# A change to a kernel

A Trainium2 kernel in raw Bass. Each change is traced through the code before it is run; then its result is given, and at the end why.

## The inputs

From the reference program:

~~~python
kernel_name = 'mk_rec_standalone_d1_rec_r8_67ad18'
~~~

The reference program's inputs, by name, type and shape:

~~~text
r_coords: float32 [2048, 10, 2]
r_region_idx: int32 [2048, 10]
r_poi_idx: int32 [2048, 10]
r_car_idx: int32 [2048]
r_week_idx: int32 [2048]
r_time_idx: int32 [2048]
L0_rec_region_tbl: float32 [1250, 8]
L0_rec_poi_tbl: float32 [64, 4]
L0_rec_car_tbl: float32 [62500, 16]
L0_rec_week_tbl: float32 [7, 3]
L0_rec_time_tbl: float32 [1440, 8]
L0_rec_W_rp: float32 [12, 32]
L0_rec_b_rp: float32 [32]
L0_rec_W_co: float32 [2, 8]
L0_rec_b_co: float32 [8]
L0_rec_conv_w: float32 [3, 40, 32]
L0_rec_conv_b: float32 [32]
L0_rec_Wih0: float32 [1024, 59]
L0_rec_Whh0: float32 [1024, 256]
L0_rec_bih0: float32 [1024]
L0_rec_bhh0: float32 [1024]
L0_rec_Wih1: float32 [1024, 256]
L0_rec_Whh1: float32 [1024, 256]
L0_rec_bih1: float32 [1024]
L0_rec_bhh1: float32 [1024]
L0_rec_W1: float32 [256, 512]
L0_rec_b1: float32 [512]
L0_rec_W2: float32 [512, 1024]
L0_rec_b2: float32 [1024]
L0_rec_W3: float32 [1024, 512]
L0_rec_b3: float32 [512]
~~~

## The kernel

This version passes the check below. Parts that the changes do not touch are left out, as marked.

~~~python
from contextlib import ExitStack
import concourse.bass as bass
from concourse import mybir
F32 = mybir.dt.float32
F32R = mybir.dt.float32r
F16 = mybir.dt.float16
BF16 = mybir.dt.bfloat16
I32 = mybir.dt.int32
ALU = mybir.AluOpType
ACT = mybir.ActivationFunctionType
AX = mybir.AxisListType
P = 128
NCOL = 512
GATE_I, GATE_F, GATE_G, GATE_O = range(4)
GATE_ORDER = (GATE_I, GATE_G, GATE_F, GATE_O)
HI, LO = 0, 1
DMA = 16
EXP_ONE = 1 << 23
EXP_MASK = 0x7F800000
EXP_LEAST = 121 * EXP_ONE
SCALE_FROM = (127 + 14 + 127) * EXP_ONE
UNSCALE_BY = 14 * EXP_ONE
class Cell:
    def __init__(self, layer, t, counts, bank0, before, slots=None, first=False, last=False, batch=None,
                 x_part=None):
        self.layer, self.t, self.first, self.last = layer, t, first, last
        self.batch, self.x_part = batch, x_part
        self.left = None
        self.leaves = False
        self.opens_f = layer == 0 and isinstance(t, int) and t == 1
        self.tile, self.half, self.rec, self.split = counts
        self.bank0 = bank0
        self.before = before
        self.read_slot, self.write_slot = slots if slots else ((t + 1) % 2, t % 2)
        self.gates = [g for g in GATE_ORDER if not (first and g == GATE_F)]
    def place(self, j, g):
        return j * len(self.gates) + self.gates.index(g)
    def bank(self, j, g):
        return (self.bank0 + self.place(j, g)) % 4
def stages(eng, nbatch, steps):
# ... lines 41 to 43 left out
    class Base:
        def __init__(self, n):
            self.batch = n
            reg = (lambda v: v) if isinstance(n, int) else snap
            self.tiles, self.halves, self.recs = reg(n * tiles), reg(n * halves), reg(n * (halves - 2))
        def tile(self, t):
            return self.tiles + (8 * t - 2 if t else 0)
        def counts(self, layer, t):
            rec = self.recs + (2 * t - 2 if t else 0)
            return self.tile(t), self.halves + 2 * t, rec, (self.halves if layer == 0 else self.recs) + 2 * t
    def cell(base, layer, t, bank0, before):
        x_part = {(0, 0): 0, (0, 1): 1, (1, 0): 2}.get((layer, t))
        return "cell", Cell(layer, t, base.counts(layer, t), bank0, before, first=(t == 0),
                            last=(layer == 1 and t == last_t), batch=base.batch, x_part=x_part)
    def body(n, following):
        base = Base(n)
        bank = 14 % 4
        yield cell(base, 1, 0, bank, (0, base.tile(2)))
        bank = (bank + 6) % 4
        with eng.Fori(0, steps - 4) as u:
# ... lines 64 to 67 left out
            yield "cell", Cell(0, t, (tile + 8, half + 2, rec + 2, half + 2), bank, (1, tile), slots=(odd, even))
            yield "cell", Cell(1, None, (tile, half, rec, rec + 2), bank, (0, tile + 16), slots=(even, odd))
        yield cell(base, 0, last_t - 1, bank, (1, base.tile(last_t - 2)))
        if following:
            yield "turn", n + 1, 0
            yield "turn", n + 1, 1
            yield "turn_emb", n + 1
        yield cell(base, 1, last_t - 2, bank, (0, base.tile(last_t)))
        yield cell(base, 0, last_t, bank, (1, base.tile(last_t - 1)))
# ... lines 77 to 82 left out
        before = (0, base.tiles + tiles)
        if following:
            yield "emb_gates", n + 1, 1
            after = Base(n + 1)
            opening = cell(after, 0, 0, bank, (1, base.tile(last_t)))
            opening[1].left = upper[1]
            yield opening
            bank = (bank + 6) % 4
            before = (0, after.tile(1))
            yield "emb_gates", n + 1, 2
            yield "conv", n + 1, 1
            yield cell(base, 1, last_t, bank, before)
            yield cell(after, 0, 1, bank, (1, base.tiles + tiles))
        else:
            yield cell(base, 1, last_t, bank, (1, base.tile(last_t)))
        yield "head", n
    assert tiles * 2 % 4 == 0
    base = Base(0)
    yield ("w1",)
    yield ("wx",)
    yield "parts", 0
    yield ("band",)
    yield "w12", 0
    yield ("poi",)
    yield "w12", 1
    yield ("scales",)
    yield "parts", 1
    yield "turn", 0, 0
    yield "conv", 0, 0
    yield "turn_emb", 0
    yield "parts", 2
    yield "emb_gates", 0, 0
    yield "head_weights", 0
    yield "emb_gates", 0, 1
    yield cell(base, 0, 0, 0, None)
    yield "turn", 0, 1
    yield "head_weights", 1
    yield "emb_gates", 0, 2
    yield "conv", 0, 1
    yield "head_weights", 2
    yield cell(base, 0, 1, 6 % 4, (0, base.tile(1)))
    yield ("set_up_done",)
    with eng.Fori(0, nbatch - 1) as n:
        yield from body(n, True)
    yield from body(nbatch - 1, False)
def build(nc, d):
    B, T, _ = d["r_coords"].shape
    REG, D_REG = d["region_tbl"].shape
    POI, D_POI = d["poi_tbl"].shape
    CAR, D_CAR = d["car_tbl"].shape
    WEEK, D_WEEK = d["week_tbl"].shape
    TIME, D_TIME = d["time_tbl"].shape
    D_RP = d["W_rp"].shape[1]
    D_CO = d["W_co"].shape[1]
    TAPS, D_NV, D_CONV = d["conv_w"].shape
    D_FEAT = D_REG + D_POI + 2
    D_EMB = D_CAR + D_WEEK + D_TIME
    D_X = D_CONV + D_EMB
    GATES, H = d["Whh0"].shape
    HK = H // P
    M = GATES // P
    D1, D2, D3 = d["W1"].shape[1], d["W2"].shape[1], d["W3"].shape[1]
    STEPS = T - TAPS + 1
    NB = B // NCOL
    GR = NCOL // P
    TT = P // D_CONV
    CH = STEPS // TT
    WIN = (TT + TAPS - 1)
    KF = WIN * D_FEAT
    Q = 32
    assert HK == 2 and M == 8 and CH == 2 and D_RP + D_CO == D_NV and D_CONV == Q and D_EMB <= Q
    assert POI & (POI - 1) == 0
    with ExitStack() as ctx:
        def sb(name, shape, dt, stack=ctx):
            return stack.enter_context(nc.sbuf_tensor(name, shape, dt))
        def sem(name):
            return ctx.enter_context(nc.semaphore(name))
# ... lines 160 to 162 left out
        idx_wrap = sb("idx_wrap", [P, NB * GR, T], F32)
# ... lines 164 to 166 left out
        emb = sb("emb", [P, GR, 4, Q], F32)
        feat_t = sb("feat_t", [KF, CH, NCOL], F32)
        relu_part = sb("relu_part", [P, NCOL], F32)
        neg_part = sb("neg_part", [P, NCOL], F32)
        tanh_part = sb("tanh_part", [P, NCOL], F32)
        conv_hi = sb("conv_hi", [P, CH, NCOL], F32R)
        conv_lo = sb("conv_lo", [P, CH, NCOL], F32R)
        emb_tanh = sb("emb_tanh", [P, NCOL], F32)
        emb_in = sb("emb_in", [P, NCOL], F32R)
        wx = sb("wx", [3 * Q, GATES], F32R)
        we = sb("we", [P, GATES], F32R)
# ... lines 178 to 181 left out
        conv_bias = sb("conv_bias", [P, 1], F32)
        gate_bias = sb("gate_bias", [P, 2, M], F32)
        unscale = sb("unscale", [P, 2, M], F32)
        ident = sb("ident", [P, P], F32)
        ident16 = sb("ident16", [P, P], F16)
        before_first = sb("before_first", [P, 1], F32)
        with ExitStack() as early:
            poi_all = sb("poi_all", [POI, NCOL * T], I32, early)
            poi_hot = sb("poi_hot", [POI, NCOL * T], BF16, early)
        x_in = sb("x_in", [3 * Q, STEPS, NCOL], F32R)
        emb_gates = sb("emb_gates", [P, M, NCOL], F32)
        with ExitStack() as setup:
            w1_nat = sb("w1_nat", [P, HK, D1], F32, setup)
# ... lines 195 to 198 left out
            PAD = (WIN - 1) * D_FEAT
# ... lines 200 to 204 left out
            poi_tbl = sb("poi_tbl", [POI, D_POI], F32, setup)
            poi_rest = sb("poi_rest", [POI, 2, D_POI], F32, setup)
            poi_part = sb("poi_part", [POI, 3, D_POI], BF16, setup)
            poi_number = sb("poi_number", [POI, 1], F32, setup)
            b2_col = sb("b2_col", [P, D2 // P], F32, setup)
            w_part = sb("w_part", [P, 2, M, H], F16, setup)
            w_nat.extend(sb(f"w_nat{i}", [P, M, H], F32, setup) for i in (1, 2))
            w3 = sb("w3", [P, D2 // P, D3], F32, setup)
            w12_t = sb("w12_t", [P, D2 // P, H + 1], F32, setup)
            b3_row = sb("b3_row", [P, D3], F32, setup)
            bias_in = sb("bias_in", [P, 2, 2, M], F32, setup)
            row_max = sb("row_max", [P, 3, M], F32, setup)
            exp_bits = sb("exp_bits", [P, 2, M], I32, setup)
            row_scale = sb("row_scale", [P, 2, M], F32, setup)
        gates, cell_c, tanh_c, h_part = [], [], [], []
        for layer in range(2):
            gates.append(sb(f"gates{layer}", [P, HK, 4, NCOL], F32))
            cell_c.append(sb(f"cell_c{layer}", [P, HK, NCOL], F32))
            tanh_c.append(sb(f"tanh_c{layer}", [P, HK, NCOL], F32))
            h_part.append(sb(f"h_part{layer}", [P, 2, 2, HK, NCOL], F16))
            if layer == 0:
                h_full = sb("h_full", [P, HK, NCOL], F32)
                ig = sb("ig", [P, HK, NCOL], F32)
        h_last = sb("h_last", [P, 2, HK, NCOL], F32R)
        y = sb("y", [P, GR, D3], F32)
        acc = ctx.enter_context(nc.psum_tensor("acc", [P, 4, NCOL], F32))
        aux = ctx.enter_context(nc.psum_tensor("aux", [P, 4, NCOL], F32))
        idx_in = {k: sem(f"{k}_in") for k in idx_raw}
        coords_in = sem("coords_in")
        poi_all_in, poi_tbl_in = sem("poi_all_in"), sem("poi_tbl_in")
        w_in = [sem(f"w_in{i}") for i in range(3)]
        wx_in = sem("wx_in")
        bias_loaded = sem("bias_loaded")
        proj_in = sem("proj_in")
        w1_in, w2_in, w3_in = sem("w1_in"), sem("w2_in"), sem("w3_in")
# ... lines 240 to 243 left out
        idx_step, idx_ready = sem("idx_step"), sem("idx_ready")
        number_ready = sem("number_ready")
        poi_step, poi_hot_ready, poi_acc, poi_put = sem("poi_step"), sem("poi_hot_ready"), sem("poi_acc"), sem("poi_put")
        coords_put = sem("coords_put")
        emb_copied = sem("emb_copied")
        prep = sem("prep")
        bias_ready = sem("bias_ready")
        wx_scaled, scaled = sem("wx_scaled"), sem("scaled")
        part_hi, part_lo = sem("part_hi"), sem("part_lo")
# ... lines 253 to 262 left out
        conv_acc = sem("conv_acc")
        relu_done, neg_done, tanh_done = sem("relu_done"), sem("neg_done"), sem("tanh_done")
        elu_step, conv_hi_put, conv_lo_put = sem("elu_step"), sem("conv_hi_put"), sem("conv_lo_put")
        x_put = [sem("x0_put"), sem("x1_put"), sem("x2_put")]
        def both(name):
            return [sem(f"{name}{layer}") for layer in range(2)]
        gate_acc, gate_act = both("gate_acc"), both("gate_act")
        gate_sum = sem("gate_sum")
        ig_done, fc_done, c_done, tanh_c_done = both("ig_done"), both("fc_done"), both("c_done"), both("tanh_c_done")
        h_full_done, h_hi_done, h_done = both("h_full_done"), both("h_hi_done"), both("h_done")
        last_step = sem("last_step")
        y_acc, y_put, y_out = sem("y_acc"), sem("y_put"), sem("y_out")
        ahead = 2
        TABLES_FIRST, TABLES = 1, 2
        OWN_STEPS = (WIN, T - WIN)
        tables = {"region": d["region_tbl"], "poi": d["poi_tbl"], "car": d["car_tbl"],
                  "week": d["week_tbl"], "time": d["time_tbl"]}
        EMB_PARTS = [[(j, g, i) for i, g in enumerate((GATE_I, GATE_G, GATE_O))] for j in range(HK)]
        EMB_PARTS.append([(j, GATE_F, 2 * j) for j in range(HK)])
        EMB_BEFORE = (0, 3, 6)
        PART_BANKS = ((0, 1, 2, 3), (1, 2, 1, 2), (0, 1, 0, 1))
        W12_TILES = (range(D2 // P // 2), range(D2 // P // 2, D2 // P))
        HEAD_BANKS = (acc[:, 3, :], aux[:, 3, :], aux[:, 0, :])
        acc_read = (gate_sum, gate_act[1])
        X_DMAS = (3 * DMA, 3 * (TT - 1) * DMA, 3 * TT * DMA)
        def is_first(n):
            return isinstance(n, int) and n == 0
        def rows_count(n, c):
            return (n * TABLES + TABLES_FIRST) * GR * OWN_STEPS[c] * DMA
        block = ctx.enter_context(nc.Block())
        @block.sync
        def _(sp):
            def load(out, src, loaded):
                sp.dma_start(out, src, allow_slow_non_contiguous=True).then_inc(loaded, DMA)
            def load_rows(k):
                load(idx_raw[k][:, :, :].rearrange("p (n g) t -> p n g t", g=GR),
                     d[f"r_{k}_idx"].rearrange("(n p g) t -> p n g t", p=P, g=GR), idx_in[k])
            load_rows("region")
            load(w_nat[0][:, :, :], d["Whh0"].rearrange("(m p) k -> p m k", p=P), w_in[0])
            for k in ("car", "week", "time"):
                load(idx_raw[k][:, :, 0].rearrange("p (n g) -> p n g", g=GR),
                     d[f"r_{k}_idx"].rearrange("(n p g) -> p n g", p=P, g=GR), idx_in[k])
            sp.wait_ge(zeroed, 3)
            wih0 = d["Wih0"].rearrange("(m p) k -> p m k", p=P)
            for q in range(3):
                load(wx_nat[:, :, q * Q:q * Q + D_CONV], wih0[:, :, 0:D_CONV], wx_in)
            for q in range(3, 7):
                load(wx_nat[:, :, q * Q:q * Q + D_EMB], wih0[:, :, D_CONV:D_X], wx_in)
            load(w1_nat[:, :, :], d["W1"].rearrange("(a p) n -> p a n", p=P), w1_in)
            load(w1_t[:, :, H], d["b1"].rearrange("(k p) -> p k", p=P), w1_in)
            load(w2[:, :, :], d["W2"].rearrange("(k p) n -> p k n", p=P), w2_in)
            load(b2_col[:, :], d["b2"].rearrange("(k p) -> p k", p=P), w2_in)
            load(proj_t[0:D_RP, PAD:PAD + D_REG + D_POI], d["W_rp"].rearrange("i o -> o i"), proj_in)
            load(proj_t[D_RP:D_NV, PAD + D_REG + D_POI:PAD + D_FEAT], d["W_co"].rearrange("i o -> o i"), proj_in)
            load(conv_w[:, :, :], d["conv_w"].rearrange("k i o -> i k o"), proj_in)
            load(proj_bias[0:D_RP, 0], d["b_rp"], proj_in)
            load(proj_bias[D_RP:D_NV, 0], d["b_co"], proj_in)
            for k in range(TT):
                load(conv_b[k * D_CONV:(k + 1) * D_CONV, 0], d["conv_b"], proj_in)
            load(poi_all[:, :], d["r_poi_idx"][0:NCOL, :].rearrange("(a b) t -> a (b t)", a=1)
                 .partition_broadcast(POI)[:, 0, :], poi_all_in)
            load(poi_tbl[:, :], d["poi_tbl"], poi_tbl_in)
            load(coords[:, :, :].rearrange("p (n g) x -> p n g x", g=GR),
                 d["r_coords"].rearrange("(n p g) t c -> p n g (t c)", p=P, g=GR), coords_in)
            for layer in range(2):
                for i, k in enumerate(("bih", "bhh")):
                    load(bias_in[:, layer, i, :], d[f"{k}{layer}"].rearrange("(m p) -> p m", p=P), bias_loaded)
            for i, k in ((1, "Wih1"), (2, "Whh1")):
                load(w_nat[i][:, :, :], d[k].rearrange("(m p) k -> p m k", p=P), w_in[i])
            load(w3[:, :, :], d["W3"].rearrange("(k p) n -> p k n", p=P), w3_in)
            load(b3_row[:, :], d["b3"].rearrange("(a n) -> a n", a=1).partition_broadcast(P)[:, 0, :], w3_in)
            load_rows("poi")
            out_rows = d["out"].rearrange("(n p g) o -> p n g o", p=P, g=GR)
            for stage in stages(sp, NB, STEPS):
                kind = stage[0]
                if kind == "conv":
                    n, c = stage[1:]
                    sp.wait_ge(conv_hi_put, n * CH + c + 1)
                    sp.wait_ge(conv_lo_put, n * CH + c + 1)
                    for k in range(TT):
                        t = c * TT + k
                        put = x_put[0 if t == 0 else c + 1]
                        for q, part in enumerate((conv_hi, conv_lo, conv_hi)):
                            sp.dma_start(x_in[q * Q:(q + 1) * Q, t, :].bitcast(F32),
                                         part[k * D_CONV:(k + 1) * D_CONV, c, :].bitcast(F32)).then_inc(put, DMA)
                elif kind == "head":
                    n = stage[1]
                    for g in range(GR):
                        sp.wait_ge(y_put, n * GR + g + 1)
                        sp.dma_start(out_rows[:, n, g, :], y[:, g, :]).then_inc(y_out, DMA)
            sp.wait_ge(y_out, NB * GR * DMA)
        @block.gpsimd
        def _(pool):
# ... lines 356 to 361 left out
            nc.gpsimd.affine_select(out=ident[:, :], in_=ident[:, :], compare_op=ALU.not_equal, fill=1.0,
                                    base=0, pattern=[[-1, P]], channel_multiplier=1).then_inc(ident_ready, 1)
            nc.gpsimd.iota(poi_number[:, :], pattern=[[0, 1]], base=0, channel_multiplier=1,
                           allow_small_or_imprecise_dtypes=True).then_inc(number_ready, 1)
            pool.wait_ge(zeroed, 3)
            for n in range(NB):
# ... lines 368 to 373 left out
                def gather(k, out, g, t, landed):
                    pool.indirect_dma_start(out, None, tables[k],
                                            bass.IndirectOffsetOnAxis(ap=idx[k][:, n * GR + g, t:t + 1], axis=0)
                                            ).then_inc(landed, DMA)
                def gather_steps(c):
                    begin = 0 if c == 0 else OWN_STEPS[0]
                    for g in range(GR):
                        for t in range(begin, begin + OWN_STEPS[c]):
                            gather("region", feat[:, g, t, 0:D_REG], g, t, rows_in[c])
                            if n:
                                gather("poi", feat[:, g, t, D_REG:D_REG + D_POI], g, t, rows_in[c])
# ... lines 385 to 387 left out
                if n == 0:
                    pool.wait_ge(coords_in, DMA)
                nc.gpsimd.tensor_copy(feat[:, :, :, D_REG + D_POI:D_FEAT],
                                      coords[:, n * GR:(n + 1) * GR, :].rearrange("p g (t c) -> p g t c", c=2)
# ... lines 392 to 394 left out
                for g in range(GR):
                    gather("car", emb[:, g, 0, 0:D_CAR], g, 0, emb_rows_in)
                    gather("week", emb[:, g, 0, D_CAR:D_CAR + D_WEEK], g, 0, emb_rows_in)
                    gather("time", emb[:, g, 0, D_CAR + D_WEEK:D_EMB], g, 0, emb_rows_in)
                pool.wait_ge(emb_rows_in, (n + 1) * 3 * GR * DMA)
                nc.gpsimd.tensor_copy(emb[:, :, 1:4, :], emb[:, :, 0, :].unsqueeze(2).to_broadcast([P, GR, 3, Q])
                                      ).then_inc(emb_copied, 1)
                gather_steps(1)
        @block.scalar
        def _(act):
            for stage in stages(act, NB, STEPS):
# ... lines 406 to 417 left out
                elif kind == "w12":
                    act.wait_ge(w2_in, 2 * DMA)
                    for m in W12_TILES[stage[1]]:
                        act.wait_ge(w12_acc, m + 1)
# ... lines 422 to 468 left out
                elif kind == "cell":
                    s = stage[1]
                    layer = s.layer
                    if s.before is None:
                        act.wait_ge(prep, 5)
                        act.wait_ge(bias_ready, 1)
                    for j in range(HK):
                        if layer == 1:
                            act.wait_ge(h_done[1], ahead + s.half + j - 1)
                        for g in s.gates:
                            count = s.tile + s.place(j, g) + 1
                            if layer == 0:
                                act.wait_ge(gate_sum, count)
                                source = gates[0][:, j, g, :]
                            else:
                                act.wait_ge(gate_acc[1], count)
                                source = acc[:, s.bank(j, g), :]
                            m = g * HK + j
                            nc.scalar.activation(gates[layer][:, j, g, :], source,
                                                 ACT.Tanh if g == GATE_G else ACT.Sigmoid,
                                                 bias=gate_bias[:, layer, m:m + 1],
                                                 scale=unscale[:, layer, m:m + 1]).then_inc(gate_act[layer], 1)
                        act.wait_ge(c_done[layer], s.half + j + 1)
# ... lines 492 to 496 left out
        def _(dve):
            nc.vector.memset(before_first[:, :], 0.0).then_inc(h_done[1], ahead)
            def indices(i, k, rows):
                dve.wait_ge(idx_in[k], DMA)
                raw = idx_raw[k]
                wrap = idx_wrap[:, :, 0:raw.shape[2]]
                if i:
                    dve.wait_ge(idx_ready, i)
                nc.vector.tensor_scalar(wrap, raw[:, :, :], 0.0, float(rows), ALU.is_lt, ALU.mult
                                        ).then_inc(idx_step, 1)
                dve.wait_ge(idx_step, 2 * i + 1)
                nc.vector.tensor_tensor(wrap, wrap, raw[:, :, :], ALU.add).then_inc(idx_step, 1)
                dve.wait_ge(idx_step, 2 * i + 2)
                nc.vector.tensor_scalar(idx[k][:, :, :], wrap, 0.0, float(rows - 1), ALU.max, ALU.min
                                        ).then_inc(idx_ready, 1)
            indices(0, "region", REG)
# ... lines 513 to 517 left out
            def row_scales(layer, matrices, steps):
                for i in matrices:
                    dve.wait_ge(w_in[i], DMA)
                    nc.vector.tensor_reduce(row_max[:, i, :], w_nat[i][:, :, :], AX.X, ALU.max,
                                            apply_absolute_value=True).then_inc(prep, 1)
                steps += len(matrices)
                dve.wait_ge(prep, steps)
                if len(matrices) == 2:
                    nc.vector.tensor_tensor(row_max[:, 1, :], row_max[:, 1, :], row_max[:, 2, :], ALU.max
                                            ).then_inc(prep, 1)
                    steps += 1
                    dve.wait_ge(prep, steps)
                bits = exp_bits[:, layer, :]
                nc.vector.tensor_scalar(bits, row_max[:, layer, :].bitcast(I32), EXP_MASK, None,
                                        ALU.bitwise_and).then_inc(prep, 1)
                dve.wait_ge(prep, steps + 1)
                nc.vector.tensor_scalar(bits, bits, float(EXP_LEAST), None, ALU.max).then_inc(prep, 1)
                dve.wait_ge(prep, steps + 2)
                nc.vector.tensor_scalar(row_scale[:, layer, :].bitcast(I32), bits, -1.0, float(SCALE_FROM),
                                        ALU.mult, ALU.add).then_inc(prep, 1)
                nc.vector.tensor_scalar(unscale[:, layer, :].bitcast(I32), bits, float(-UNSCALE_BY), None,
                                        ALU.add).then_inc(prep, 1)
                dve.wait_ge(prep, steps + 4)
            def scale_weights(i):
                layer = 0 if i == 0 else 1
                nc.vector.tensor_tensor(w_nat[i][:, :, :], w_nat[i][:, :, :],
                                        row_scale[:, layer, :].unsqueeze(2).to_broadcast([P, M, H]), ALU.mult
                                        ).then_inc(scaled, 1)
            def low_parts(i):
                dve.wait_ge(part_hi, i + 1)
                nc.vector.tensor_tensor(w_part[:, LO, :, :], w_nat[i][:, :, :], w_part[:, HI, :, :], ALU.subtract
                                        ).then_inc(part_lo, 1)
            row_scales(0, (0,), 0)
            scale_weights(0)
            def add_embeddings(s, j, g):
                dve.wait_ge(gate_acc[0], s.tile + s.place(j, g) + 1)
                nc.vector.tensor_tensor(gates[0][:, j, g, :], acc[:, s.bank(j, g), :], emb_gates[:, g * HK + j, :],
                                        ALU.add).then_inc(gate_sum, 1)
            def sums(s, layer, j):
                dve.wait_ge(emb_gates_put, s.batch * M + EMB_BEFORE[j + 1])
                for g in s.gates:
                    add_embeddings(s, j, g)
            def update_c(s, layer, j):
                tile = s.tile + j * len(s.gates)
                c = cell_c[layer][:, j, :]
                i_gate, f_gate, g_gate = (gates[layer][:, j, g, :] for g in (GATE_I, GATE_F, GATE_G))
                if layer == 0 and not s.first:
                    if s.opens_f:
                        dve.wait_ge(emb_gates_put, (s.batch + 1) * M)
                    for g in s.gates[0:-1]:
                        add_embeddings(s, j, g)
                dve.wait_ge(gate_act[layer], tile + 2)
                if s.first:
                    nc.vector.tensor_tensor(c, i_gate, g_gate, ALU.mult).then_inc(c_done[layer], 1)
                else:
                    nc.vector.tensor_tensor(ig[:, j, :], i_gate, g_gate, ALU.mult).then_inc(ig_done[layer], 1)
                if not s.first:
# ... lines 575 to 579 left out
                    dve.wait_ge(fc_done[layer], s.rec + (j + 1))
                    nc.vector.tensor_tensor(c, c, ig[:, j, :], ALU.add).then_inc(c_done[layer], 1)
            def update_h(s, layer, j):
                split = s.split + j
# ... lines 584 to 586 left out
                if s.last:
# ... lines 588 to 592 left out
                    nc.vector.tensor_tensor(h_last[:, LO, j, :], h_full[:, j, :], h_last[:, HI, j, :].bitcast(F32),
                                            ALU.subtract).then_inc(h_done[layer], 1)
                    return
                hi = h_part[layer][:, s.write_slot, HI, j, :]
# ... lines 597 to 600 left out
                dve.wait_ge(h_hi_done[layer], split + 1)
                nc.vector.tensor_tensor(lo, h_full[:, j, :], hi, ALU.subtract).then_inc(h_done[layer], 1)
            for stage in stages(dve, NB, STEPS):
                kind = stage[0]
                if kind == "wx":
                    dve.wait_ge(wx_in, 7 * DMA)
                    nc.vector.tensor_tensor(wx_nat[:, :, :], wx_nat[:, :, :],
                                            row_scale[:, 0, :].unsqueeze(2).to_broadcast([P, M, 7 * Q]), ALU.mult
                                            ).then_inc(wx_scaled, 1)
                    for b in range(4):
                        out, rows = (wx, 3 * Q) if b < 2 else (we, 4 * Q)
                        cols = slice(b % 2 * NCOL, (b % 2 + 1) * NCOL)
                        bank = (b + 2) % 4
                        dve.wait_ge(wx_hi_put, b + 1)
                        nc.vector.tensor_tensor(out[2 * Q:rows, cols], acc[2 * Q:rows, bank, :],
                                                out[2 * Q:rows, cols].bitcast(F32), ALU.subtract
                                                ).then_inc(wx_lo_put, 1)
                elif kind == "parts":
                    i = stage[1]
                    low_parts(i)
                    if i == 0:
                        dve.wait_ge(bias_loaded, 4 * DMA)
                        nc.vector.tensor_tensor(gate_bias[:, :, :], bias_in[:, :, 0, :], bias_in[:, :, 1, :],
                                                ALU.add).then_inc(bias_ready, 1)
                    if i == 2:
                        indices(4, "poi", POI)
                elif kind == "band":
                    dve.wait_ge(band_acc, 2)
                    nc.vector.tensor_copy(conv_band[:, :], aux[0:KF, 0, 0:P]).then_inc(band_put, 1)
                    nc.vector.tensor_tensor(conv_bias[:, :], aux[:, 1, 0:1], conv_b[:, :], ALU.add).then_inc(band_put, 1)
                elif kind == "poi":
                    dve.wait_ge(poi_all_in, DMA)
                    nc.vector.tensor_scalar(poi_all[:, :], poi_all[:, :], float(-POI), float(POI - 1), ALU.max, ALU.min
                                            ).then_inc(poi_step, 1)
                    dve.wait_ge(poi_step, 1)
                    nc.vector.tensor_scalar(poi_all[:, :], poi_all[:, :], POI - 1, None, ALU.bitwise_and
                                            ).then_inc(poi_step, 1)
                    dve.wait_ge(poi_step, 2)
                    dve.wait_ge(number_ready, 1)
                    nc.vector.tensor_scalar(poi_hot[:, :], poi_all[:, :], poi_number[:, 0:1], None, ALU.is_equal
                                            ).then_inc(poi_hot_ready, 1)
                    dve.wait_ge(poi_tbl_in, DMA)
                    rest = poi_tbl
                    for i in range(3):
                        nc.vector.tensor_copy(poi_part[:, i, :], rest[:, :] if i == 0 else poi_rest[:, i - 1, :]
                                              ).then_inc(poi_hot_ready, 1)
                        if i < 2:
                            dve.wait_ge(poi_hot_ready, i + 2)
                            nc.vector.tensor_tensor(poi_rest[:, i, :], rest[:, :] if i == 0 else poi_rest[:, i - 1, :],
                                                    poi_part[:, i, :], ALU.subtract).then_inc(poi_step, 1)
                            dve.wait_ge(poi_step, i + 3)
                    dve.wait_ge(poi_acc, 1)
                    part_rows = aux[:, 3, 0:GR * T * 3 * D_POI].rearrange("p (r s) -> p r s", s=3 * D_POI)
                    nc.vector.tensor_copy(poi_sum[:, :, :], part_rows[:, :, 2 * D_POI:3 * D_POI]
                                          ).then_inc(poi_step, 1)
                    dve.wait_ge(poi_step, 5)
                    nc.vector.tensor_tensor(poi_sum[:, :, :], poi_sum[:, :, :], part_rows[:, :, D_POI:2 * D_POI],
                                            ALU.add).then_inc(poi_step, 1)
                    dve.wait_ge(poi_step, 6)
                    nc.vector.tensor_tensor(feat[:, :, :, D_REG:D_REG + D_POI],
                                            poi_sum[:, :, :].rearrange("p (g t) f -> p g t f", g=GR),
                                            part_rows[:, :, 0:D_POI].rearrange("p (g t) f -> p g t f", g=GR),
                                            ALU.add).then_inc(poi_put, 1)
                elif kind == "scales":
                    row_scales(1, (1, 2), 5)
                    scale_weights(1)
                    scale_weights(2)
                elif kind == "turn_emb":
                    n = stage[1]
                    dve.wait_ge(emb_act, n + 1)
                    nc.vector.tensor_copy(emb_in[:, :], emb_tanh[:, :]).then_inc(emb_step, 1)
                    dve.wait_ge(emb_step, n + 1)
                    for q in (1, 3):
                        rows = slice(q * Q, (q + 1) * Q)
                        nc.vector.tensor_tensor(emb_in[rows, :], emb_tanh[rows, :], emb_in[rows, :].bitcast(F32),
                                                ALU.subtract).then_inc(emb_ready, 1)
                elif kind == "conv":
                    n, c = stage[1:]
                    chunk = n * CH + c
                    dve.wait_ge(relu_done, chunk + 1)
                    nc.vector.tensor_scalar(neg_part[:, :], aux[:, 3, :], conv_bias[:, 0:1], 0.0,
                                            ALU.add, ALU.min).then_inc(neg_done, 1)
                    dve.wait_ge(tanh_done, chunk + 1)
                    nc.vector.tensor_scalar(neg_part[:, :], tanh_part[:, :], -1.0, 1.0, ALU.mult, ALU.add
                                            ).then_inc(elu_step, 1)
                    dve.wait_ge(elu_step, chunk * 4 + 1)
                    nc.vector.reciprocal(neg_part[:, :], neg_part[:, :]).then_inc(elu_step, 1)
                    dve.wait_ge(elu_step, chunk * 4 + 2)
                    nc.vector.scalar_tensor_tensor(neg_part[:, :], tanh_part[:, :], 2.0, neg_part[:, :],
                                                   ALU.mult, ALU.mult).then_inc(elu_step, 1)
                    dve.wait_ge(elu_step, chunk * 4 + 3)
                    nc.vector.tensor_tensor(relu_part[:, :], relu_part[:, :], neg_part[:, :], ALU.add
                                            ).then_inc(elu_step, 1)
                    dve.wait_ge(elu_step, chunk * 4 + 4)
                    if not is_first(n):
                        for i in ((0, 1) if c == 0 else (2,)):
                            dve.wait_ge(x_put[i], n * X_DMAS[i])
                    nc.vector.tensor_copy(conv_hi[:, c, :], relu_part[:, :]).then_inc(conv_hi_put, 1)
                    dve.wait_ge(conv_hi_put, chunk + 1)
                    nc.vector.tensor_tensor(conv_lo[:, c, :], relu_part[:, :], conv_hi[:, c, :].bitcast(F32),
                                            ALU.subtract).then_inc(conv_lo_put, 1)
                elif kind == "head_weights" and stage[1] < HK:
                    a = stage[1]
                    dve.wait_ge(head_put, a + 1)
                    nc.vector.tensor_tensor(w_head[:, LO, a, :], HEAD_BANKS[a], w_head[:, HI, a, :].bitcast(F32),
                                            ALU.subtract).then_inc(head_low_put, 1)
                elif kind == "head_weights" and stage[1] == HK:
                    dve.wait_ge(head_acc, HK + 1)
                    dve.wait_ge(w3_in, 2 * DMA)
                    nc.vector.tensor_tensor(b_head[:, :], HEAD_BANKS[HK], b3_row[:, :], ALU.add).then_inc(head_put, 1)
                elif kind == "cell":
                    s = stage[1]
                    layer = s.layer
                    if s.first and layer == 0:
                        sums(s, layer, 0)
                        if s.left is not None:
                            update_h(s.left, 1, 1)
                        update_c(s, layer, 0)
# ... lines 719 to 722 left out
                    elif layer == 0:
# ... lines 724 to 726 left out
                        update_h(s, layer, 1)
                    else:
                        update_c(s, layer, 0)
                        update_h(s, layer, 0)
# ... lines 731 to 733 left out
                elif kind == "head":
                    n = stage[1]
                    for g in range(GR):
                        dve.wait_ge(y_acc, n * GR + g + 1)
                        nc.vector.tensor_tensor(y[:, g, :], aux[:, g, :], b_head[:, :], ALU.add
                                                ).then_inc(y_put, 1)
                    if not isinstance(n, int):
                        dve.wait_ge(y_out, (n + 1) * GR * DMA)
        @block.tensor
        def _(pe):
            pe.wait_ge(ident_ready, 1)
            for stage in stages(pe, NB, STEPS):
                kind = stage[0]
                if kind == "w1":
                    pe.wait_ge(w1_in, 2 * DMA)
                    for k in range(D1 // P):
                        for a in range(HK):
# ... lines 751 to 785 left out
                elif kind == "band":
                    pe.wait_ge(part_put, 2)
                    pe.wait_ge(proj_in, (5 + TT) * DMA)
                    for s in range(TT):
                        for k in range(TAPS):
# ... lines 791 to 799 left out
                elif kind == "poi":
                    pe.wait_ge(part_put, 2 * HK)
                    pe.wait_ge(poi_hot_ready, 4)
                    hot = poi_hot[:, :].rearrange("k (p g t) -> k g t p", g=GR, t=T)
                    for g in range(GR):
# ... lines 805 to 809 left out
                elif kind == "w12":
                    pe.wait_ge(w1_put, 2)
                    pe.wait_ge(w2_in, 2 * DMA)
                    pe.wait_ge(wx_lo_put, 4)
                    for m in W12_TILES[stage[1]]:
# ... lines 815 to 869 left out
                elif kind == "head_weights":
                    a = stage[1]
                    if a == 0:
                        pe.wait_ge(w3_in, 2 * DMA)
                        pe.wait_ge(w12_put, 2 * D2 // P)
                    elif a == 1:
                        pe.wait_ge(relu_done, 1)
# ... lines 877 to 885 left out
                elif kind == "cell":
# ... lines 887 to 893 left out
                    for j in range(HK):
                        for g in s.gates:
# ... lines 896 to 917 left out
                            if not s.first:
                                for c in range(HK):
                                    if opens:
                                        pe.wait_ge(h_done[layer], s.half + (c - 1 + (ahead if layer == 1 else 0)))
                                    for a, b in ((HI, HI), (HI, LO), (LO, HI)):
                                        mm = nc.tensor.matmul(bank, wh[:, own_w, a, c, rows],
# ... lines 924 to 937 left out
_PREFIX = "L0_rec_"
_OUT = (2048, 512)
def kernel(**inputs):
# ... lines 941 to 946 left out
    for name, value in inputs.items():
        a = _np.ascontiguousarray(value)
        arrays[f"in_{name}"] = a
        tensors[name.replace(_PREFIX, "")] = nc.dram_tensor(f"in_{name}", a.shape, _mybir.dt.from_np(a.dtype),
                                                            kind="ExternalInput").ap()
    tensors["out"] = nc.dram_tensor("out_0", _OUT, _mybir.dt.from_np(_np.dtype("float32")),
# ... lines 953 to 956 left out
~~~

## The check

Each version is built for the chip and then run in the instruction-level simulator with its race detector on. The run must end, and the outputs must be finite and agree with the reference within bounds. A version can fail by a data race, a semaphore race, a deadlock, NaN or inf, wrong values, a read of memory that it has not written, or a refusal by the build. The simulator fills memory that was never written with NaN and refuses most reads of bytes that still belong to an earlier tile.

## Change 1, to the kernel above

~~~diff
--- before.py
+++ after.py
@@ -106,13 +106,13 @@
     yield ("poi",)
     yield "w12", 1
     yield ("scales",)
+    yield "turn", 0, 0
     yield "parts", 1
-    yield "turn", 0, 0
     yield "conv", 0, 0
     yield "turn_emb", 0
+    yield "head_weights", 0
     yield "parts", 2
     yield "emb_gates", 0, 0
-    yield "head_weights", 0
     yield "emb_gates", 0, 1
     yield cell(base, 0, 0, 0, None)
     yield "turn", 0, 1
@@ -310,6 +310,9 @@
                 load(wx_nat[:, :, q * Q:q * Q + D_EMB], wih0[:, :, D_CONV:D_X], wx_in)
             load(w1_nat[:, :, :], d["W1"].rearrange("(a p) n -> p a n", p=P), w1_in)
             load(w1_t[:, :, H], d["b1"].rearrange("(k p) -> p k", p=P), w1_in)
+            load(poi_all[:, :], d["r_poi_idx"][0:NCOL, :].rearrange("(a b) t -> a (b t)", a=1)
+                 .partition_broadcast(POI)[:, 0, :], poi_all_in)
+            load(poi_tbl[:, :], d["poi_tbl"], poi_tbl_in)
             load(w2[:, :, :], d["W2"].rearrange("(k p) n -> p k n", p=P), w2_in)
             load(b2_col[:, :], d["b2"].rearrange("(k p) -> p k", p=P), w2_in)
             load(proj_t[0:D_RP, PAD:PAD + D_REG + D_POI], d["W_rp"].rearrange("i o -> o i"), proj_in)
@@ -319,9 +322,6 @@
             load(proj_bias[D_RP:D_NV, 0], d["b_co"], proj_in)
             for k in range(TT):
                 load(conv_b[k * D_CONV:(k + 1) * D_CONV, 0], d["conv_b"], proj_in)
-            load(poi_all[:, :], d["r_poi_idx"][0:NCOL, :].rearrange("(a b) t -> a (b t)", a=1)
-                 .partition_broadcast(POI)[:, 0, :], poi_all_in)
-            load(poi_tbl[:, :], d["poi_tbl"], poi_tbl_in)
             load(coords[:, :, :].rearrange("p (n g) x -> p n g x", g=GR),
                  d["r_coords"].rearrange("(n p g) t c -> p n g (t c)", p=P, g=GR), coords_in)
             for layer in range(2):
@@ -619,9 +619,26 @@
                     i = stage[1]
                     low_parts(i)
                     if i == 0:
-                        dve.wait_ge(bias_loaded, 4 * DMA)
-                        nc.vector.tensor_tensor(gate_bias[:, :, :], bias_in[:, :, 0, :], bias_in[:, :, 1, :],
-                                                ALU.add).then_inc(bias_ready, 1)
+                        dve.wait_ge(poi_all_in, DMA)
+                        nc.vector.tensor_scalar(poi_all[:, :], poi_all[:, :], float(-POI), float(POI - 1), ALU.max, ALU.min
+                                                ).then_inc(poi_step, 1)
+                        dve.wait_ge(poi_step, 1)
+                        nc.vector.tensor_scalar(poi_all[:, :], poi_all[:, :], POI - 1, None, ALU.bitwise_and
+                                                ).then_inc(poi_step, 1)
+                        dve.wait_ge(poi_step, 2)
+                        dve.wait_ge(number_ready, 1)
+                        nc.vector.tensor_scalar(poi_hot[:, :], poi_all[:, :], poi_number[:, 0:1], None, ALU.is_equal
+                                                ).then_inc(poi_hot_ready, 1)
+                        dve.wait_ge(poi_tbl_in, DMA)
+                        rest = poi_tbl
+                        for i in range(3):
+                            nc.vector.tensor_copy(poi_part[:, i, :], rest[:, :] if i == 0 else poi_rest[:, i - 1, :]
+                                                  ).then_inc(poi_hot_ready, 1)
+                            if i < 2:
+                                dve.wait_ge(poi_hot_ready, i + 2)
+                                nc.vector.tensor_tensor(poi_rest[:, i, :], rest[:, :] if i == 0 else poi_rest[:, i - 1, :],
+                                                        poi_part[:, i, :], ALU.subtract).then_inc(poi_step, 1)
+                                dve.wait_ge(poi_step, i + 3)
                     if i == 2:
                         indices(4, "poi", POI)
                 elif kind == "band":
@@ -629,26 +646,6 @@
                     nc.vector.tensor_copy(conv_band[:, :], aux[0:KF, 0, 0:P]).then_inc(band_put, 1)
                     nc.vector.tensor_tensor(conv_bias[:, :], aux[:, 1, 0:1], conv_b[:, :], ALU.add).then_inc(band_put, 1)
                 elif kind == "poi":
-                    dve.wait_ge(poi_all_in, DMA)
-                    nc.vector.tensor_scalar(poi_all[:, :], poi_all[:, :], float(-POI), float(POI - 1), ALU.max, ALU.min
-                                            ).then_inc(poi_step, 1)
-                    dve.wait_ge(poi_step, 1)
-                    nc.vector.tensor_scalar(poi_all[:, :], poi_all[:, :], POI - 1, None, ALU.bitwise_and
-                                            ).then_inc(poi_step, 1)
-                    dve.wait_ge(poi_step, 2)
-                    dve.wait_ge(number_ready, 1)
-                    nc.vector.tensor_scalar(poi_hot[:, :], poi_all[:, :], poi_number[:, 0:1], None, ALU.is_equal
-                                            ).then_inc(poi_hot_ready, 1)
-                    dve.wait_ge(poi_tbl_in, DMA)
-                    rest = poi_tbl
-                    for i in range(3):
-                        nc.vector.tensor_copy(poi_part[:, i, :], rest[:, :] if i == 0 else poi_rest[:, i - 1, :]
-                                              ).then_inc(poi_hot_ready, 1)
-                        if i < 2:
-                            dve.wait_ge(poi_hot_ready, i + 2)
-                            nc.vector.tensor_tensor(poi_rest[:, i, :], rest[:, :] if i == 0 else poi_rest[:, i - 1, :],
-                                                    poi_part[:, i, :], ALU.subtract).then_inc(poi_step, 1)
-                            dve.wait_ge(poi_step, i + 3)
                     dve.wait_ge(poi_acc, 1)
                     part_rows = aux[:, 3, 0:GR * T * 3 * D_POI].rearrange("p (r s) -> p r s", s=3 * D_POI)
                     nc.vector.tensor_copy(poi_sum[:, :, :], part_rows[:, :, 2 * D_POI:3 * D_POI]
@@ -665,6 +662,9 @@
                     row_scales(1, (1, 2), 5)
                     scale_weights(1)
                     scale_weights(2)
+                    dve.wait_ge(bias_loaded, 4 * DMA)
+                    nc.vector.tensor_tensor(gate_bias[:, :, :], bias_in[:, :, 0, :], bias_in[:, :, 1, :],
+                                            ALU.add).then_inc(bias_ready, 1)
                 elif kind == "turn_emb":
                     n = stage[1]
                     dve.wait_ge(emb_act, n + 1)
~~~

### Trace

1. The hunks, in order.
 - Stage list: `"turn", 0, 0` goes before `"parts", 1`, and `"head_weights", 0` goes before `"parts", 2`. SP, ACT, DVE and PE walk this list. PSUM banks from `PART_BANKS` and `HEAD_BANKS` are touched.
 - SP: the loads of `poi_all` and `poi_tbl` are issued earlier. Semaphores `poi_all_in` and `poi_tbl_in`.
 - DVE `"parts"`, i == 0: the `gate_bias` sum leaves. The one-hot and three-part split of the POI table enter. Buffers `poi_all`, `poi_hot`, `poi_part`, `poi_rest`; semaphores `poi_step`, `poi_hot_ready`.
 - DVE `"poi"`: the same block leaves, and the stage starts at `dve.wait_ge(poi_acc, 1)`.
 - DVE `"scales"`: the `gate_bias` sum enters. Semaphores `bias_loaded`, `bias_ready`.

2. Stage order. Does `"turn", 0, 0` before `"parts", 1` make a cycle? `poi_put` comes from DVE's `"poi"`, which stays earlier. `low_parts(1)` waits `part_hi` >= 2, which needs ACT's high part, and the scaling it reads is done in `"scales"`, also earlier. No printed wait points forward. The PE and ACT bodies of turn and parts, and the banks they use, are left out, so their bank hand-over cannot be settled here.

3. `head_weights` 0 uses `HEAD_BANKS[0]`, `acc[:, 3, :]`. PE waits `w3_in` and `w12_put` of `2 * D2 // P`; both `"w12"` stages are earlier and the w3 load stands only behind SP's wait for `zeroed` >= 3. DVE waits `head_put` >= 1, produced inside that stage. No printed wait depends on `"parts", 2`. `PART_BANKS[2]` names banks 0 and 1 only, not 3. The emb_gates PE lines are left out.

4. SP loads. Could the earlier `poi_all` load hit live bytes? `poi_all` and `poi_hot` are in the closed `early` stack, so `x_in` and `emb_gates`, allocated afterwards, take those bytes. The first writers of those two are the conv DMAs, after `conv_lo_put`, and the emb_gates stage, both long after. SP waits only `zeroed` >= 3 before these loads, so they all get issued. This closes: an earlier load only moves further from the later users.

5. `gate_bias` in `"scales"`. The printed reader is ACT's `"cell"`, with `act.wait_ge(bias_ready, 1)` when `s.before is None`. The first cell comes after `"scales"` in the list, so `bias_ready` reaches 1 in time, and `bias_loaded` gets its 64 from four SP loads. ACT lines 422 to 468 are left out.

6. POI block, counts. `poi_step`: the clamp gives 1, the AND gives 2, the two subtractions give 3 and 4, waited as `i + 3`. In `"poi"` the first copy gives 5, waited as 5, then 6. `poi_hot_ready`: 1 from the compare, then 2, 3, 4, with waits 2 and 3 for i = 0, 1; PE waits 4. `number_ready` comes from Pool's iota, which waits on nothing printed from this stage. `rest = poi_tbl` is bound in the new place before use. The counts agree.

7. POI block, Python names. The `"parts"` branch starts with `i = stage[1]`. The moved block holds `for i in range(3):`. In the old `"poi"` branch nothing used `i` afterwards. What follows it here? Directly after comes
 `if i == 2:` / `indices(4, "poi", POI)`.
 For stage `"parts", 0`: `i` is 0, `low_parts(0)` is emitted, `if i == 0` is entered, and the loop leaves `i` = 2. The test `i == 2` is then true, so `indices(4, "poi", POI)` is emitted in parts 0. For `"parts", 1`, `i` is 1 and neither branch runs. For `"parts", 2`, `i` is 2 and `indices(4, "poi", POI)` is emitted again. The function now runs twice with i = 4.

8. First call, in parts 0. `idx_in["poi"]` reaches 16 from `load_rows("poi")`, the last SP load, which nothing blocks; there is no deadlock. `dve.wait_ge(idx_ready, 4)` requires calls 0 to 3; call 0 is printed, and the lines that would hold 1 to 3 are left out (513 to 517), but call 4's own counts in the passing code fit four earlier calls. With `idx_step` at 8, the first op makes 9, the wait is 9, the second makes 10, the wait is 10, and the third makes `idx_ready` 5. This call is sound.

9. Second call, in parts 2. `idx_step` already stands at 10.
 - `tensor_scalar(wrap, raw, ...)` writes `idx_wrap` and will make `idx_step` 11.
 - `dve.wait_ge(idx_step, 9)` is met at once by the first call's increments.
 - `tensor_tensor(wrap, wrap, raw, ALU.add)` reads and writes the `idx_wrap` bytes that the instruction directly before it is writing, with no effective wait.
 - `dve.wait_ge(idx_step, 10)` is also met already, so the final `tensor_scalar` reads `wrap` unordered with the add.
 The Trainium skill's VectorE page states that the drain between two Vector instructions does not make a same-engine read after write safe. Nothing else stands between these instructions.

10. Does another accessor matter? The second call rewrites `idx["poi"]`, which Pool's gathers read when `n` is nonzero. Pool's wait for it is left out, but a wait for `idx_ready` at 5 would be met by the first call, so a second unordered pair is possible. In value the second call recomputes the same clamp from an unchanged `idx_raw`, so wrong numbers are not the first sign.

11. Class of the fault. A stale count meets the waits, but those increments come from earlier instructions of the same queue, in a fixed order; what lacks order is the pair of accesses to `idx_wrap`. That is a data race on every schedule, because both waits are satisfied before the instructions are issued. The bank hand-overs of steps 2 and 3 are only possible faults and would be of the same letter.

12. Forecast: the shadowed `i` makes `indices(4, "poi", POI)` run twice, and the second run's `tensor_tensor` on `idx_wrap` is unordered with the `tensor_scalar` before it. The race detector should report a data race in SBUF. A semaphore race is the nearest alternative.

Verdict before the run: it fails with a data race (chance of passing: 4 in 100).

### Result

The version failed with a data race.

~~~text
RaceCondition: Single-core race (core 0)
READ(idx_wrap) without proper synchronization with prior op WRITE(idx_wrap) which is DVE instruction #66, but this READ is only synchronized with DVE instructions through #61.
Prior Instruction I-2181 : DVE TensorScalarPtr wait:S[idx_ready]>=4 out=[dt.float32@idx_wrap_set:[[160, 128], [1, 160]]] in=[dt.int32@poi_raw_set:[[160, 128], [1, 160]], 0, 64] op0=AluOpType.is_lt reverse0=False op1=AluOpType.mult reverse1=False apply_transpose=False is_tensor_scalar_addr=False is_scalar_tensor_tensor=False is_tensor_tensor_scan=False negate_second_output=False  update:S[idx_step]++1
Current Instruction I-2183 : DVE TensorTensor wait:S[idx_step]>=9 out=[dt.float32@idx_wrap_set:[[160, 128], [1, 160]]] in=[dt.float32@idx_wrap_set:[[160, 128], [1, 160]], dt.int32@poi_raw_set:[[160, 128], [1, 160]]] op=AluOpType.add  update:S[idx_step]++1
~~~

## Trying a fix

Steps 7 and 9 found this fault: I-2183 is the add in the second `indices(4, "poi", POI)`, its wait `idx_step` >= 9 already met, so it reads `idx_wrap` unordered with DVE #66, I-2181. The moved loop's `i` must not reach `if i == 2:`.

~~~diff
--- before.py
+++ after.py
@@ -640,5 +640,5 @@
                                                         poi_part[:, i, :], ALU.subtract).then_inc(poi_step, 1)
                                 dve.wait_ge(poi_step, i + 3)
-                    if i == 2:
+                    elif i == 2:
                         indices(4, "poi", POI)
                 elif kind == "band":
~~~

With `elif`, the branch for stage 0 excludes the index call whatever the loop leaves in `i`, and stage 2 still makes it once, so `idx_step` 9 and 10 count their own producers again. The patch adds no wait, count or buffer. The risk that remains is the moved `"turn", 0, 0` and `"head_weights", 0`: their bank hand-overs are partly left out and the first fault may have hidden a race there. A pass is likely. Chance of passing: 82 in 100.

The patched version passed the check.

The pass confirms that one index call leaves `idx_wrap` ordered, and that the new stage order holds in this simulator run, its bank hand-overs included; the patched version was not run on a chip. The patch cures the fault and gives up no part of the change. The loop still leaves `i` at 2, so a test of `i` added after that branch would read the wrong stage.

## Why change 1 failed

The rule is the one that the Trainium skill's VectorE page gives: the drain does not make a same-engine read after write safe without a semaphore. A chip is therefore exposed to the same hazard; whether this full-tile add would read stale elements there was not tried. Before the change the loop stood in `"poi"`, where nothing read `i` after it, so the index call ran once and its waits counted its own increments.

The trace in hindsight. Step 7 decided it, and step 9 named the pair and the stale wait.

Step 11's "on every schedule" holds on recount: the first call's last op waited for `idx_step` >= 10, so the waits for 9 and 10 are both met before the second call begins.

Step 8 rested on left-out lines for calls 1 to 3. The message's `idx_ready` >= 4 only repeats the argument 4 of the call, but the run reached the second call, so the first had got past the same wait, which agrees with the count that step 8 inferred. Steps 2 and 3 left PSUM bank hand-over open; the patched version keeps that stage order and passes, so the check found no fault there. Step 10's possible second pair, on `idx["poi"]`, needs both calls; the patched version makes only the one in `"parts", 2`.

To carry over. When a block with its own loop is moved into a branch, check whether the loop variable rebinds a name that the code tests afterwards, and whether a step then runs twice with semaphore counts written for one run.
